# A change to a kernel

A Trainium2 kernel in raw Bass. Each change is traced through the code before it is run; then its result is given, and at the end why.

## The inputs

From the reference program:

~~~python
kernel_name = 'mk_decoder_postln_d1_seqx_r4_542f23'
~~~

The reference program's inputs, by name, type and shape:

~~~text
x: float32 [8, 512, 256]
ctx_1024: float32 [8, 512, 256]
L0_attn_Wqkv: float32 [256, 768]
L0_attn_Wout: float32 [256, 256]
L0_xattn_w_q: float32 [256, 256]
L0_xattn_b_q: float32 [256]
L0_xattn_w_k: float32 [256, 256]
L0_xattn_b_k: float32 [256]
L0_xattn_w_v: float32 [256, 256]
L0_xattn_b_v: float32 [256]
L0_xattn_w_o: float32 [256, 256]
L0_xattn_b_o: float32 [256]
L0_ffn_gate_w: float32 [8, 256]
L0_ffn_we_gate: float32 [8, 256, 256]
L0_ffn_we_up: float32 [8, 256, 256]
L0_ffn_we_down: float32 [8, 256, 256]
L0_ffn_ws_gate: float32 [512, 256]
L0_ffn_ws_up: float32 [512, 256]
L0_ffn_ws_down: float32 [256, 512]
~~~

## The kernel

This version passes the check below. Parts that the changes do not touch are left out, as marked.

~~~python
import concourse.bass as bass
from concourse import mybir
from contextlib import ExitStack
from dataclasses import dataclass, field
import numpy as np
F32 = mybir.dt.float32
F32R = mybir.dt.float32r
ALU = mybir.AluOpType
ACT = mybir.ActivationFunctionType
AX = mybir.AxisListType
P = 128
B, T, D = 8, 512, 256
H, HD = 16, 16
TT = T // P
FC = D // P
HG = 4
NG = H // HG
HM = H // FC
NSC, RING = 3, 4
# ... lines 20 to 27 left out
SIDE = 64
NPROD = 3 * HD
HI, LO = 0, 1
SLOTS = 4
# ... lines 32 to 34 left out
SELF, CROSS = 0, 1
# ... lines 36 to 68 left out
C5 = {
# ... lines 70 to 72 left out
    12: [("xt", 0, 7)], 13: [("nm1", 0, 6)], 14: [("xt", 1, 7)], 15: [("cq", 0, 7)],
}
C6 = {
    0: [("ck", 0, 7)], 1: [("nm1", 1, 6), ("ot1", 0, 5)], 2: [("ot1", 1, 5), ("cq", 1, 7)],
    3: [("ot1", 2, 5), ("ck", 1, 7)], 4: [("ot1", 3, 5), ("cv", 0, 7)], 5: [("nm1", 2, 6), ("cv", 1, 7)], 7: [("nt1", 0, 5)],
# ... lines 78 to 87 stand in the diff
SPLIT = ("q", "k", "ck", "cq", "xt", "nt0", "nt1", "nm0", "nm1", "x", "c")
def exists(b):
    return not isinstance(b, int) or 0 <= b < B
# ... lines 91 to 93 left out
class Half:
# ... lines 95 to 119 left out
    def ring_users(self):
        users = []
        for s in range(STEPS):
            turn = self.maxima(s)
# ... lines 124 to 130 left out
    def owners(self):
        last = self.before.owners() if self.before else [None] * RING
# ... lines 133 to 145 left out
    return kind in PER and kind not in ("x", "c")
def job_at(kind):
    return NM_AT if kind in ("nm0", "nm1") else JOB_AT
# ... lines 149 to 155 left out
        before = (CROSS, b - 3) if exists(b - 3) else (SELF, b - 1)
    else:
        before = (SELF, b + LAG) if exists(b + LAG) else (CROSS, b - 1)
    return alive(before)
def values_room(inst):
    return 2 if isinstance(inst[1], int) and inst in ((SELF, 1), (CROSS, B - 2)) else inst[0]
# ... lines 162 to 165 left out
def first(k, before=None):
    cur, nxt, prv = alive((SELF, k)), alive((CROSS, k - 2)), alive((CROSS, k - 3))
    return Half("first", shifted(TASKS[FIRST], k), before, cur, nxt, prv, alive((SELF, k - 1)), prv,
                k=k, loads={2: [("x", k + 1), ("xin", k)]}, cross={1: (k - 2, 0), 6: (k - 2, 1)},
                stacks=stacks_of(cur, nxt, prv), result={14: k - 3}, clear=k)
def second(k, before=None):
# ... lines 172 to 174 left out
def before_loop():
    lead = first(-1)
    lead.loads, lead.clear = {0: [("x", 0)]}, None
    own = second(-1, lead)
    own.loads = {8: [("x", 1)]}
    own.table = {**own.table, 11: [("x", 0, 1)], 15: [("q", 0, 1)]}
    s0, s1, s2, c0 = (SELF, 0), (SELF, 1), (SELF, 2), (CROSS, 0)
    own0 = Half("own0", S0, own, s0, s1, None, None, None, loads={2: [("xin", 0), ("x", 2)]}, own={3: (1, 0), 7: (1, 1)},
                stacks=stacks_of(s0, s1, None), clear=0)
    own1 = Half("own1", S1, own0, s1, s2, s0, None, s0, loads={2: [("c", 0)], 11: [("xin", 1)]}, own={3: (2, 0), 7: (2, 1)},
                stacks=stacks_of(s1, s2, s0), clear=1)
    own2 = Half("own2", S2, own1, s2, c0, s1, s0, s1, loads={2: [("x", 3)], 11: [("xin", 2)]}, cross={1: (0, 0), 6: (0, 1)},
                stacks=stacks_of(s2, c0, s1), clear=2)
# ... lines 188 to 190 left out
def behind_loop():
    s7, c4, c5, c6, c7 = (SELF, B - 1), (CROSS, B - 4), (CROSS, B - 3), (CROSS, B - 2), (CROSS, B - 1)
    seventh = first(B - 1, second(B - 2))
    seventh.table = {**seventh.table, **shifted(S7, B - 1)}
# ... lines 195 to 203 stand in the diff
    return b * PER[kind] + n + 1
def upto_x1b(b):
    return b * (TT + 1) + TT
def wait_alone(eng, s, value, met, least):
# ... lines 208 to 245 stand in the diff
        mv = sb("mv", [P, TT, 2])
        rstd = sb("rstd", [P, TT, 1])
# ... lines 248 to 254 left out
        x2_rows = x2[0:B * T, :].rearrange("(i t p) d -> i p t d", t=TT, p=P)
        raw_w = [sem("raw_w0"), sem("raw_w1")]
        w_hi, w_ready, consts = sem("w_hi"), sem("w_ready"), sem("consts")
        consts_dma = sem("consts_dma")
        in_sem = {n: sem(f"{n}_in") for n in ("x", "c", "xin")}
        job_done = {k: sem(f"{k}_done") for k in PER if k not in ("x", "c")}
        read = {k: sem(f"{k}_read") for k in job_done}
        hi_done = {k: sem(f"{k}_hi") for k in SPLIT}
        lo_done = {k: sem(f"{k}_lo") if k in ("q", "k", "x", "c") else read[k] for k in SPLIT}
        sin_done = {k: sem(f"{k}_sin") for k in ("q", "k")}
        roped = {k: sem(f"{k}_roped") for k in ("q", "k")}
        self_out = [sem(f"self_out{m}") for m in range(FC)]
        cross_out = [sem(f"cross_out{m}") for m in range(FC)]
        stack_in = [[sem(f"stack_in{a}{g}") for g in range(NG)] for a in range(2)]
        smax_done, max_done, st_done, exp_done, pv_done, oev_done = (
            [sem(f"{n}{a}") for a in range(2)] for n in ("smax", "max", "st", "exp", "pv", "oev"))
# ... lines 271 to 277 stand in the diff
                half(h)
            with eng.Fori(3, B - 1) as k:
                half(first(k, second(k - 1)))
                half(second(k, first(k)))
            for h in behind_loop():
# ... lines 283 to 288 stand in the diff
        def place_of(n):
            g, u, i = n // (HG * TT), n // TT % HG, n % TT
# ... lines 291 to 296 left out
        def _(sp):
            for a in (SELF, CROSS):
                sp.dma_start(staged_w(a), w_att[:, :, columns(a)]).then_inc(raw_w[a], 16)
            sp.dma_start(trig[:, :, :], tables).then_inc(consts_dma, 16)
            sp.dma_start(bcol[:, :, :], b_cols).then_inc(consts_dma, 16)
            sp.dma_start(bo[:, :], bo_rows).then_inc(consts_dma, 16)
            def mrows(a, b, g):
                sp.wait_ge(read[f"nm{a}"], upto(f"nm{a}", b, g))
                for part in (HI, LO):
                    for par in range(2):
                        row, of = SIDE * par + NPROD + part, slice(2 * TT * par, 2 * TT * par + 2 * TT)
# ... lines 308 to 310 left out
            def stack(inst, before, g):
# ... lines 312 to 319 left out
                for r, (qp, kp) in enumerate(((HI, HI), (HI, LO), (LO, HI))):
                    for s, part in ((0, qp), (1, kp)):
                        src = (hbm_cross if a else hbm_self)[m, rows, 2 * s + part, :]
                        for par in range(2):
                            row = SIDE * par + HD * r
                            sp.dma_start(qk[row:row + HD, s, 2 * g:2 * g + 2, :].bitcast(F32),
                                         src.rearrange("(h y d) t -> y d h t", y=2, d=HD)[par]).then_inc(stack_in[a][g], 16)
            def stacked(a, b, m):
                if isinstance(b, int) and b:
                    for g in (2 * m, 2 * m + 1):
# ... lines 330 to 337 stand in the diff
                        sp.wait_ge(lo_done["x"], upto("x", b - 1, 0))
                    sp.dma_start(raw[:, :, :], xT[b, :, :, :]).then_inc(in_sem["x"], 16)
                elif name == "c":
                    if exists(b + LAG):
                        wait_alone(sp, lo_done["x"], upto("x", b + LAG, 0), consts_dma, 48)
                    else:
                        sp.wait_ge(lo_done["c"], upto("c", b - 1, 0))
                    sp.dma_start(raw[:, :, :], cT[b, :, :, :]).then_inc(in_sem["c"], 16)
                else:
                    if exists(b - 1):
                        wait_alone(sp, read["w0"], upto("w0", b - 1, 1), consts_dma, 48)
                    sp.dma_start(xin[:, :, :], x[b, :, :, :]).then_inc(in_sem["xin"], 16)
            def half(h):
# ... lines 351 to 354 left out
                for s in range(STEPS):
# ... lines 356 to 372 left out
                    if s == 10 and h.clear is not None:
                        sp.dma_start(shares[h.clear, :, :, :], zeros[:, :].unsqueeze(1).to_broadcast([P, CLEAR, ROW])) \
                            .then_inc(cleared, 16)
                        for rows in spare_rows:
                            sp.dma_start(rows[h.clear, :, :, :],
                                         zeros[0:SPARE_P, 0:D].unsqueeze(1).to_broadcast([SPARE_P, SPARE_A, D])) \
                                .then_inc(cleared, 16)
                    if s in h.result and exists(h.result[s]):
                        b = h.result[s]
                        wait_alone(sp, ln_done[CROSS], b * TT + TT, consts_dma, 48)
                        sp.dma_start(x2_rows[b, :, :, :], res[:, :, :]).then_inc(x2_out, 16)
# ... lines 384 to 390 stand in the diff
            nc.gpsimd.memset(ident[:, :], 0.0).then_inc(consts, 1)
            pool.wait_ge(consts, 1)
# ... lines 393 to 403 left out
            def split_lo(kind, b, n, out, value, high):
                pool.wait_ge(hi_done[kind], upto(kind, b, n))
                nc.gpsimd.tensor_tensor(out, value, high.bitcast(F32), ALU.subtract).then_inc(lo_done[kind], 1)
            def half(h):
                for s in range(STEPS):
                    for kind, n, b in h.table.get(s, []):
                        if kind in ("q", "k"):
                            c = 0 if kind == "q" else 1
                            pool.wait_ge(read[kind], upto(kind, b, n))
                            nc.gpsimd.tensor_tensor(rot[:, c, :], rot[:, c, :], trig[:, 1, :], ALU.mult) \
                                .then_inc(sin_done[kind], 1)
                            pool.wait_ge(sin_done[kind], upto(kind, b, n))
                            nc.gpsimd.tensor_tensor(cosq[:, c, :], cosq[:, c, :], rot[:, c, :], ALU.add) \
                                .then_inc(roped[kind], 1)
                        if kind in ("qf", "kf"):
                            c = 0 if kind == "qf" else 1
# ... lines 420 to 426 stand in the diff
                            pool.wait_ge(mv_done[a], b * TT + 2 * n + 2)
                            nc.gpsimd.tensor_tensor(rstd[:, at, :], mv[:, at, 1:2], eps[:, at, :], ALU.add) \
# ... lines 429 to 451 left out
        def _(act):
# ... lines 453 to 459 left out
            def split_hi(kind, b, n, out, value, bias=None):
                if kind in job_done and kind not in ("q", "k"):
                    act.wait_ge(job_done[kind], upto(kind, b, n))
                if bias is None:
                    ins = nc.scalar.activation(out, value, ACT.Copy)
                else:
                    ins = nc.scalar.activation(out, value, ACT.Identity, bias=bias)
                ins.then_inc(hi_done[kind], 1)
# ... lines 468 to 485 left out
            def task(kind, n, b, slot):
# ... lines 487 to 494 left out
                if kind in ("v", "cv"):
# ... lines 496 to 500 left out
                    act.wait_ge(job_done[kind], upto(kind, b, n))
                    nc.scalar.activation(va[:, room, 2 * n:2 * n + 2, :, 0:HD],
                                         bank(slot).rearrange("p (t h d) -> p t h d", t=2, h=H),
                                         ACT.Copy).then_inc(read[kind], 1)
                if kind == "x":
# ... lines 506 to 512 stand in the diff
                if kind in ("ln0", "ln1"):
                    normalize(kind, n, b)
                if kind == "ck":
                    stage_free(b, n)
                    split_hi(kind, b, n, stage[:, n, 2, :], bank(slot), bcol[:, 1, n:n + 1])
                if kind == "cq":
                    stage_free(b, n)
                    split_hi(kind, b, n, stage[:, n, 0, :], bank(slot), bcol[:, 0, n:n + 1])
                if kind == "nt1":
                    room_free((CROSS, b))
                    split_hi(kind, b, n, nf[:, HI, n, :], bank(slot), bcol[:, 2, n:n + 1])
# ... lines 524 to 530 stand in the diff
                a = int(kind[2])
                if a == SELF and n == 0:
                    wait_done(act, job_done["xt"], "xt", b - 1, 1)
                    if exists(b - 1):
                        act.wait_ge(x1b_done, upto_x1b(b - 1))
# ... lines 536 to 575 left out
        def _(dve):
# ... lines 577 to 583 left out
            def split_lo(kind, b, n, out, high, value, bias=None):
                dve.wait_ge(hi_done[kind], upto(kind, b, n))
                if bias is None:
                    ins = nc.vector.tensor_tensor(out, value, high.bitcast(F32), ALU.subtract)
                else:
                    ins = nc.vector.scalar_tensor_tensor(out=out, in0=value, scalar=bias, in1=high.bitcast(F32),
                                                         op0=ALU.add, op1=ALU.subtract)
                ins.then_inc(read[kind], 1)
            def maximum(inst, before, n, slot):
                (a, b), g = inst, n // (HG * TT)
                par, pair, c = place_of(n)
# ... lines 595 to 603 left out
            def task(kind, n, b, slot):
                if kind in ("q", "k"):
# ... lines 606 to 614 left out
                    dve.wait_ge(job_done[kind], upto(kind, b, n))
                    nc.vector.tensor_tensor(cosq[:, c, :], bank(slot), trig[:, 0, :], ALU.mult)
                    nc.vector.stream_shuffle(rot[:, c, :], bank(slot), [p ^ 1 for p in range(32)]) \
                        .then_inc(read[kind], 1)
                if kind == "ck":
                    split_lo(kind, b, n, stage[:, n, 3, :], stage[:, n, 2, :], bank(slot), bcol[:, 1, n:n + 1])
                if kind == "cq":
                    split_lo(kind, b, n, stage[:, n, 1, :], stage[:, n, 0, :], bank(slot), bcol[:, 0, n:n + 1])
                if kind == "nt0":
# ... lines 624 to 630 stand in the diff
                             bank(slot)[0:HG * TT, 0:P])
                if kind in ("ot0", "ot1"):
                    a = int(kind[2])
                    heads = bank(slot).rearrange("p (h e) -> p h e", h=H)
                    if n == 0:
                        before = previous((a, b))
                        if before:
                            dve.wait_ge(job_done[f"nt{before[0]}"], upto(f"nt{before[0]}", before[1], 1))
                    dve.wait_ge(job_done[kind], upto(kind, b, n))
                    nc.vector.reciprocal(rden[:, n, :], heads[:, :, HD]).then_inc(rden_done[a], 1)
                    dve.wait_ge(rden_done[a], upto(kind, b, n))
# ... lines 642 to 647 left out
                        dve.wait_ge(in_sem["xin"], b * 16 + 16)
# ... lines 649 to 666 left out
            def half(h):
                slots = h.slots
                for s in range(STEPS):
                    turn = h.maxima(s)
# ... lines 671 to 683 left out
        def _(pe):
# ... lines 685 to 713 left out
            def turn(n, slot, src):
                for t in range(TT):
                    ins = nc.tensor.transpose(bank(slot)[:, P * t:P * t + P], src[:, t, P * n:P * n + P], ident[:, :])
                return ins
            def job(kind, n, b, slot):
# ... lines 719 to 724 left out
                elif kind == "cq":
                    pe.wait_ge(lo_done["xt"], upto("xt", b, 1))
                    ins = by_feature(kind, n, slot, xg)
                elif kind in ("ot0", "ot1"):
                    pe.wait_ge(oev_done[int(kind[2])], b * NG + NG)
                    for g in range(NG):
                        ins = nc.tensor.transpose(bank(slot)[:, P * g:P * g + P], ot[:, g, P * n:P * n + P], ident[:, :])
                elif kind in ("nt0", "nt1"):
                    a = kind[2]
                    pe.wait_ge(read[f"ot{a}"], upto(f"ot{a}", b, TT - 1))
                    ins = turn(n, slot, on)
                elif kind in ("w0", "w1"):
# ... lines 737 to 742 stand in the diff
                else:
                    a = int(kind[2])
                    pe.wait_ge(max_done[a], b * NMAX + (n + 1) * HG * TT)
                    ins = nc.tensor.transpose(bank(slot)[0:HG * TT, 0:P], nm[:, n % 2, :], ident[:, :])
                ins.then_inc(job_done[kind], 1)
            def scores_max(inst, n, slot):
                (a, b), g = inst, n // (HG * TT)
                par, pair, c = place_of(n)
# ... lines 751 to 784 left out
            def half(h):
# ... lines 786 to 795 left out
                for s in range(STEPS):
                    turn = h.maxima(s)
# ... lines 798 to 812 left out
NE = 8
NSHARED = 2
EXPERTS = list(range(NE, NE + NSHARED)) + list(range(NE))
NX = len(EXPERTS)
I = 256
# ... lines 818 to 822 left out
NCH = CAP // CH
# ... lines 824 to 836 left out
HELD = 3
EARLY = 2
JOBS = [(i, 0) for i in range(B)] + [(i, 1) for i in range(B - EARLY, B)] + [(i, 1) for i in range(B - EARLY)]
LATE = B + EARLY
MARGIN = 4
MOMENTS_AT = {(12, 0): 0, (12, 1): 1, (13, 0): 2, (13, 1): 3, (14, 0): 4, (15, 0): 5, (15, 1): 6}
# ... lines 843 to 856 stand in the diff
        before = sb("before", [P, P], BF16)
# ... lines 858 to 862 left out
        warm = sb("warm", [P, 2, B])
# ... lines 864 to 870 stand in the diff
        ym = sb("ym", [P, MARGIN, TT, D])
# ... lines 872 to 880 left out
        scat = sb("scat", [P, HELD, 2, TT], U32)
        sel = sb("sel", [P, TT + 1, NE], BF16)
        carry = sb("carry", [P, 1, NE])
        xs = sb("xs", [P, NCH, CT, ROW])
        cw = sb("cw", [P, KEPT, CT, 1])
# ... lines 886 to 895 stand in the diff
        ps_dn = ctx.enter_context(nc.psum_tensor("ps_dn", [P, 2, T], F32))
        ps_t = ctx.enter_context(nc.psum_tensor("ps_t", [P, 2, T], F32))
        logits = ps_t[:, 1, 0:TT * NE].rearrange("p (t e) -> p t e", t=TT)
        counts = ps_t[:, 1, P:P + (TT + 1) * NE].rearrange("p (t e) -> p t e", e=NE)
        w_in = [sem("w_in0"), sem("w_in1")]
        wg_in, idx_in = sem("wg_in"), sem("idx_in")
        w_hi, w_lo, consts, ready = sem("we_hi"), sem("we_lo"), sem("consts2"), sem("ready")
        x_in = [sem(f"x2_in{q}") for q in range(HELD)]
        xt_done, xhi_done, xlo_done = sem("xt2_done"), sem("xhi_done"), sem("xlo_done")
        logits_done, shift_done, exp_done, step_done, cnt_done = (
            sem("logits_done"), sem("shift_done"), sem("rexp_done"), sem("step_done"), sem("cnt_done"))
        gu_done, silu_done, h_done, hhi_done, hlo_done = (
            sem("gu_done"), sem("silu_done"), sem("h_done"), sem("hhi_done"), sem("hlo_done"))
        dn_done, ym_done = sem("dn_done"), sem("ym_done")
        sums_out = [sem("sums_out0"), sem("sums_out1")]
        scattered = [sem(f"scattered{q}") for q in range(HELD)]
        xs_in = [sem(f"xs_in{c}") for c in range(NCH)]
        picked = sem("picked")
        added = [sem(f"added{c}") for c in range(NCH)]
        even_in = [sem(f"even_in{s}") for s in range(3)]
        odd_in = [sem(f"odd_in{n}") for n in range(HELD)]
# ... lines 917 to 923 stand in the diff
            if not (isinstance(value, int) and value <= 0):
                eng.wait_ge(s, value)
        def by_pairs(eng, count, body, unit=1):
# ... lines 927 to 950 left out
        def split_next(kk, j):
# ... lines 952 to 955 left out
            par = (j // NCH + 1) % 2
            return n, par, (kk + 1 if par else kk + 2) + 1
        even_rows = sums[0:TOKENS, :].rearrange("(i t p) d -> i p t d", t=TT, p=P)
        odd_rows = x2[0:TOKENS, :].rearrange("(i t p) d -> i p t d", t=TT, p=P)
        @block.sync
        def _(sp):
            def load_block(i):
                sp.dma_start(xin[:, i % HELD, :, 0:D], odd_rows[i]).then_inc(x_in[i % HELD], 16)
# ... lines 964 to 984 stand in the diff
                    load_weights(i + 3, EXPERTS[i + 3])
            def load_chunk(g, c):
                sp.dma_start(xs[:, c, :, :], slots_x[g]).then_inc(xs_in[c], 16)
            for i in range(B - HELD, B):
                sp.wait_ge(scattered[i % HELD], PER_BLOCK * (i // HELD + 1))
# ... lines 990 to 1030 left out
        def _(pool):
# ... lines 1032 to 1036 left out
            nc.gpsimd.memset(xin[:, :, :, D:ROW], 0.0).then_inc(consts, 1)
# ... lines 1038 to 1042 left out
                                    base=0, pattern=[[1, P]], channel_multiplier=-1).then_inc(consts, 1)
            pool.wait_ge(consts, 9)
# ... lines 1045 to 1050 stand in the diff
                        nc.gpsimd.indirect_dma_start(
                            rows_x, bass.IndirectOffsetOnAxis(ap=scat[:, q, c, t:t + 1], axis=0), xin[:, q, t, :],
# ... lines 1053 to 1087 left out
                nc.gpsimd.tensor_tensor(shift[:, q, :, :], shift[:, q, :, :], rstd[:, q, :, :], ALU.mult) \
                    .then_inc(rstd_done, 1)
# ... lines 1090 to 1103 stand in the diff
            def scores(i):
                act.wait_ge(shift_done, i + 1)
# ... lines 1106 to 1113 left out
            def h_hi(j, c):
# ... lines 1115 to 1120 left out
                nc.scalar.activation(hf[:, j % 2, HI, c, :], h[:, c, :], ACT.Copy).then_inc(hhi_done, 1)
            def keep(j):
                for pair in range(2):
                    act.wait_ge(dn_done, of_job(j, pair))
                    if pair == 0 and MARGIN <= j < B + MARGIN:
# ... lines 1126 to 1143 stand in the diff
                h_hi(i, 1)
                if i + 1 < B:
# ... lines 1146 to 1171 left out
            def chunk(kk, j):
# ... lines 1173 to 1188 left out
                if nxt:
                    n, par, loaded = nxt
# ... lines 1191 to 1210 left out
                        norm(NORM_AT[j, c])
            for n in range(6, B):
# ... lines 1213 to 1221 stand in the diff
                dve.wait_ge(w_hi, n + 2)
                nc.vector.tensor_tensor(weights[at][:, LO, :, :, :].rearrange("p a f i -> p (a f i)"),
                                        wraw[:, par, :, :, :].rearrange("p a f i -> p (a f i)"),
# ... lines 1225 to 1236 stand in the diff
            mx, total_e, inv, top1, j1, top2, j2, den = (r4[:, k, :, :] for k in range(8))
            shifted, e, s, eq, cand, rest, pos, past, weight = (r32[:, k, :, :] for k in range(9))
# ... lines 1239 to 1307 left out
            def h_lo(j, c):
                dve.wait_ge(hhi_done, of_job(j, c))
                nc.vector.tensor_tensor(hf[:, j % 2, LO, c, :], h[:, c, :], hf[:, j % 2, HI, c, :].bitcast(F32),
# ... lines 1311 to 1320 stand in the diff
                product(i, 1)
                h_lo(i, 1)
                place(i)
                if 1 <= i < 4:
                    split_lo(i, i % 2, i)
# ... lines 1326 to 1348 left out
            def chunk(kk, j):
# ... lines 1350 to 1361 left out
                if nxt:
                    n, par, loaded = nxt
# ... lines 1364 to 1396 left out
        def _(pe):
# ... lines 1398 to 1403 left out
                                               stop=(n == len(pairs) - 1 and k == len(parts) - 1))
                return ins
# ... lines 1406 to 1412 stand in the diff
                ins.then_inc(xt_done, 1)
            def count(i):
                pe.wait_ge(step_done, i * ROUTE_STEPS + SELECTED)
                nc.tensor.matmul(counts[:, :, :], before[:, :], sel[:, :, :], start=True, stop=False)
                for d in range(1, TT + 1):
                    ins = nc.tensor.matmul(counts[:, d:, :], ones[:, :], sel[:, 0:TT + 1 - d, :], start=False,
                                           stop=(d == TT))
                ins.then_inc(cnt_done, 1)
            def gate_up(j, c):
                i, n = JOBS[j]
                for kind in range(2):
                    read = h_done if kind else silu_done
# ... lines 1425 to 1431 left out
            def down(j):
                i, n = JOBS[j]
                pe.wait_ge(hlo_done, of_job(j, IC - 1))
                for pair in range(2):
                    if j == LATE:
                        pe.wait_ge(ym_done, out_of_chunk(CHUNKS - 2 + pair, CT - 1))
                    else:
                        if j > B + MARGIN:
                            pe.wait_ge(total_done, 2 * (j - 1 - B) + pair + 1)
                        else:
                            after(pe, ym_done, out_of_job(j - 1, pair) if j else 0)
                    for half in range(2):
                        t = P * (2 * pair + half)
                        ins = products(ps_dn[:, pair, D * half:D * half + D],
                                       [(lambda a, c=c: hf[:, j % 2, a, c, t:t + P], lambda b, c=c: weights[n][:, b, 2, c, :])
# ... lines 1447 to 1473 stand in the diff
            def chunk_turn(g, p, c, e):
                pe.wait_ge(xs_in[c], 16 * (e + 1))
                if is_chunk(g - 2):
                    pe.wait_ge(xlo_done, TURNS + g - 1)
                else:
                    pe.wait_ge(xlo_done, TURNS)
# ... lines 1480 to 1527 left out
            down(NJ - 1)
# ... lines 1529 to 1539 stand in the diff
        return np.ascontiguousarray(a.reshape(a.shape[0], TT, P, D).transpose(0, 2, 1, 3))
    def by_feature(a):
        return np.ascontiguousarray(a.transpose(0, 2, 1).reshape(a.shape[0], FC, P, T).transpose(0, 2, 1, 3))
# ... lines 1543 to 1554 left out
    w_moe = np.ascontiguousarray(np.stack([gate, up, down], axis=1).reshape(NX, 3, FC, P, I).transpose(0, 3, 1, 2, 4))
# ... lines 1556 to 1568 left out
def kernel(**inputs):
# ... lines 1570 to 1575 left out
    scratch = {n: nc.dram_tensor(n, s, F32, kind="Internal").ap() for n, s in SCRATCH.items()}
# ... lines 1577 to 1580 left out
~~~

## The check

Each version is built for the chip and then run in the instruction-level simulator with its race detector on. The run must end, and the outputs must be finite and agree with the reference within bounds. A version can fail by a data race, a semaphore race, a deadlock, NaN or inf, wrong values, a read of memory that it has not written, or a refusal by the build. The simulator fills memory that was never written with NaN and refuses most reads of bytes that still belong to an earlier tile.

## Change 1, to the kernel above

~~~diff
--- before.py
+++ after.py
@@ -78,10 +78,12 @@
     8: [("nt1", 1, 5)], 9: [("nm1", 3, 6), ("w1", 0, 5)], 10: [("w1", 1, 5)], 11: [("ln1", 0, 5)], 12: [("ln1", 1, 5)],
     13: [("nm1", 0, 7)], 14: [("x1b", 0, 7)],
 }
+AHEAD = 3
 C7 = {
-    1: [("nm1", 1, 7), ("ot1", 0, 6)], 2: [("ot1", 1, 6)], 3: [("ot1", 2, 6)], 4: [("ot1", 3, 6)], 5: [("nm1", 2, 7)],
-    7: [("nt1", 0, 6)], 8: [("nt1", 1, 6)], 9: [("nm1", 3, 7), ("w1", 0, 6)], 10: [("w1", 1, 6)], 11: [("ln1", 0, 6)], 12: [("ln1", 1, 6)],
-    14: [("x1b", 0, 8)],
+    0: [("c", 0, B)], 1: [("nm1", 1, 7), ("ot1", 0, 6)], 2: [("ot1", 1, 6)], 3: [("ot1", 2, 6)], 4: [("ot1", 3, 6)],
+    5: [("nm1", 2, 7), ("c", 0, B + 1)], 6: [("xt", 0, B), ("c", 0, B + 2)], 7: [("nt1", 0, 6)], 8: [("nt1", 1, 6)],
+    9: [("nm1", 3, 7), ("w1", 0, 6)], 10: [("w1", 1, 6)], 11: [("xt", 1, B), ("ln1", 0, 6)], 12: [("xt", 0, B + 1), ("ln1", 1, 6)],
+    13: [("xt", 1, B + 1)], 14: [("xt", 0, B + 2), ("x1b", 0, 8)], 15: [("xt", 1, B + 2)],
 }
 PER = {"q": 2, "k": 2, "v": 2, "ck": 2, "cv": 2, "xt": 2, "cq": 2, "nt0": 2, "nt1": 2, "w0": 2, "w1": 2,
        "ot0": TT, "ot1": TT, "nm0": NG, "nm1": NG, "x": 1, "c": 1}
@@ -195,9 +197,10 @@
     seventh.loads[2].append(("c", B - 2))
     fifth = Half("cross5", C5, seventh, c5, c6, s7, c4, s7, loads={2: [("c", B - 1)]}, cross={1: (B - 2, 0), 6: (B - 2, 1)},
                  stacks=stacks_of(c5, c6, s7))
-    sixth = Half("cross6", C6, fifth, c6, c7, c5, s7, c5, cross={1: (B - 1, 0), 6: (B - 1, 1)},
+    sixth = Half("cross6", C6, fifth, c6, c7, c5, s7, c5, loads={9: [("ahead", 0)], 12: [("ahead", 1), ("ahead", 2)]},
+                 cross={1: (B - 1, 0), 6: (B - 1, 1)},
                  stacks=stacks_of(c6, c7, c5), result={14: B - 3})
-    last = Half("cross7", C7, sixth, c7, None, c6, c5, c6, stacks={0: (c7, c6, 3)}, result={14: B - 2})
+    last = Half("cross7", C7, sixth, c7, None, c6, c5, c6, loads={0: [("ahead", 3)]}, stacks={0: (c7, c6, 3)}, result={14: B - 2})
     post = Half("post", shifted(TASKS[FIRST], B + 2), last, None, None, c7, c6, c7, result={14: B - 1})
     return [seventh, fifth, sixth, last, post]
 def upto(kind, b, n):
@@ -208,38 +211,40 @@
     value = value if isinstance(value, int) else eng.snap(eng.to_reg(value))
     eng.wait_ge(met, least)
     eng.wait_ge(s, value)
-def attention_phase(nc, x, xT, cT, w_att, tables, b_cols, bo_rows, x2, hbm_self, hbm_cross, slots_x, sums):
+def attention_phase(nc, x, xT, cT, w_att, tables, b_cols, bo_rows, x2, hbm_self, hbm_cross, slots_x, sums,
+                    w_first, x2_out, rooms):
+    expert_rooms, block_rooms, raw_rooms = rooms
     with ExitStack() as ctx:
         def sb(name, shape, dt=F32):
             return ctx.enter_context(nc.sbuf_tensor(name, shape, dt))
         def sem(name):
             return ctx.enter_context(nc.semaphore(name))
+        stage = sb("stage", [P, FC, SLOTS, T], F32R)
+        nf = sb("nf", [P, 2, FC, T], F32R)
+        ot = sb("ot", [P, NG, T])
+        x1 = sb("x1", [P, TT, D])
+        xf = sb("xf", [P, 2, FC, T], F32R)
+        cf = sb("cf", [P, 2, FC, T], F32R)
+        xg = sb("xg", [P, 2, FC, T], F32R)
+        qk = sb("qk", [P, 2, H // 2, T], F32R)
+        on = sb("on", [P, TT, D])
+        res = sb("res", [P, TT, D])
+        raw = sb("raw", [P, FC, T])
+        cosq = sb("cosq", [P, 2, T])
         w = sb("w", [P, 2, FC, NW], F32R)
         ident = sb("ident", [P, P])
         trig = sb("trig", [P, 2, T])
         bcol = sb("bcol", [P, 3, FC])
         bo = sb("bo", [P, D])
         xin = sb("xin", [P, TT, D])
-        raw = sb("raw", [P, FC, T])
-        xf = sb("xf", [P, 2, FC, T], F32R)
-        cf = sb("cf", [P, 2, FC, T], F32R)
-        nf = sb("nf", [P, 2, FC, T], F32R)
-        xg = sb("xg", [P, 2, FC, T], F32R)
-        ot = sb("ot", [P, NG, T])
-        on = sb("on", [P, TT, D])
-        res = sb("res", [P, TT, D])
         rot = res[:, :, :].rearrange("p (a u) d -> p a (u d)", a=2)
-        cosq = sb("cosq", [P, 2, T])
         shift = sb("shift1", [P, TT, 1])
         mone = sb("mone1", [P, TT, 1])
-        stage = sb("stage", [P, FC, SLOTS, T], F32R)
-        qk = sb("qk", [P, 2, H // 2, T], F32R)
         va = sb("va", [P, 3, TT, H, 2 * HD])
         prob = sb("prob", [P, 2, HG, T])
         nm = sb("nm", [P, 2, HG * TT])
         mst = sb("mst", [HG * TT, 2, 2, P], F32R)
         rden = sb("rden", [P, TT, H])
-        x1 = sb("x1", [P, TT, D])
         x1b = sb("x1b", [P, TT, D])
         x1c = sb("x1c", [P, TT, D])
         st6 = sb("st6", [P, TT, 6])
@@ -271,7 +276,7 @@
         mrow_in = [[sem(f"mrow_in{a}{g}") for g in range(2)] for a in range(2)]
         rden_done, stat_done, mv_done, var_done, rstd_done, ln_done = (
             [sem(f"{n}{a}") for a in range(2)] for n in ("rden", "stat", "mv", "var", "rstd", "ln"))
-        x1b_done, x2_out, cleared = sem("x1b_done"), sem("x2_out"), sem("cleared")
+        x1b_done, cleared = sem("x1b_done"), sem("cleared")
         block = ctx.enter_context(nc.Block())
         def every_period(eng, half):
             for h in before_loop():
@@ -283,6 +288,10 @@
                 half(h)
         def bank(slot):
             return ps_ring[:, slot, :]
+        def is_ahead(b):
+            return isinstance(b, int) and b >= B
+        def rows_ahead(i):
+            return (xin[:, :, :], trig[:, :, :].rearrange("p a (u d) -> p (a u) d", d=D), x1[:, :, :])[i]
         def wait_done(eng, s, kind, b, n):
             if exists(b):
                 eng.wait_ge(s, upto(kind, b, n))
@@ -330,8 +339,27 @@
                         sp.wait_ge(stack_in[a][g], b * 192)
             spare_rows = [rows[B * T:, :].rearrange("(k p a) d -> k p a d", k=B, p=SPARE_P) for rows in (sums, x2)]
             shares = slots_x.rearrange("g p t d -> (g p t) d").rearrange("(k p a) d -> k p a d", k=B, p=P)
+            def load_ahead(n):
+                if n == 0:
+                    sp.wait_ge(lo_done["c"], upto("c", B - 1, 0))
+                    sp.wait_ge(lo_done["k"], upto("k", B - 1, 1))
+                    sp.wait_ge(lo_done["q"], upto("q", B - 1, 1))
+                    sp.dma_start(raw_rooms[:, 0, :, :, :], w_first).then_inc(in_sem["c"], 16)
+                else:
+                    if n == 1:
+                        sp.wait_ge(read["w0"], upto("w0", B - 1, 1))
+                        sp.wait_ge(x2_out, AHEAD * 16)
+                    if n == 2:
+                        sp.wait_ge(roped["k"], upto("k", B - 1, 1))
+                        sp.wait_ge(roped["q"], upto("q", B - 1, 1))
+                    if n == 3:
+                        sp.wait_ge(x1b_done, upto_x1b(B - 1))
+                        sp.wait_ge(job_done["xt"], upto("xt", B - 1, 1))
+                    sp.dma_start(rows_ahead(n - 1), x2_rows[n - 1, :, :, :]).then_inc(in_sem["xin"], 16)
             def load(name, b):
-                if name == "x":
+                if name == "ahead":
+                    load_ahead(b)
+                elif name == "x":
                     if exists(b - 3):
                         wait_alone(sp, lo_done["c"], upto("c", b - 3, 0), consts_dma, 48)
                     elif b:
@@ -384,7 +412,7 @@
                     if s in h.stacks and h.stacks[s][0]:
                         stack(*h.stacks[s])
             every_period(sp, half)
-            sp.wait_ge(x2_out, B * 16)
+            sp.wait_ge(x2_out, (B - 1) * 16)
             sp.wait_ge(cleared, 3 * B * 16)
         @block.gpsimd
         def _(pool):
@@ -420,7 +448,10 @@
                             split_lo(kind[0], b, n, stage[:, n, 2 * c + LO, :], cosq[:, c, :], stage[:, n, 2 * c, :])
                         if kind == "x":
                             split_lo("x", b, 0, xf[:, LO, :, :], raw[:, :, :], xf[:, HI, :, :])
-                        if kind == "c":
+                        if kind == "c" and is_ahead(b):
+                            split_lo("c", b, 0, expert_rooms[:, 0, LO, b - B, :, :], raw_rooms[:, 0, b - B, :, :],
+                                     expert_rooms[:, 0, HI, b - B, :, :])
+                        elif kind == "c":
                             split_lo("c", b, 0, cf[:, LO, :, :], raw[:, :, :], cf[:, HI, :, :])
                         if kind in ("w0", "w1"):
                             a, at = int(kind[1]), slice(2 * n, 2 * n + 2)
@@ -506,7 +537,12 @@
                     act.wait_ge(in_sem["x"], b * 16 + 16)
                     wait_done(act, job_done["v"], "v", b - 1, 1)
                     split_hi("x", b, 0, xf[:, HI, :, :], raw[:, :, :])
-                if kind == "c":
+                if kind == "c" and is_ahead(b):
+                    act.wait_ge(in_sem["c"], B * 16 + 16)
+                    for m in range(FC):
+                        act.wait_ge(cross_out[m], B * 16)
+                    split_hi("c", b, 0, expert_rooms[:, 0, HI, b - B, :, :], raw_rooms[:, 0, b - B, :, :])
+                elif kind == "c":
                     act.wait_ge(in_sem["c"], b * 16 + 16)
                     wait_done(act, job_done["cv"], "cv", b - 1, 1)
                     split_hi("c", b, 0, cf[:, HI, :, :], raw[:, :, :])
@@ -524,7 +560,7 @@
                 if kind == "nt0":
                     room_free((SELF, b))
                     split_hi(kind, b, n, nf[:, HI, n, :], bank(slot))
-                if kind == "xt":
+                if kind == "xt" and not is_ahead(b):
                     wait_done(act, job_done["cq"], "cq", b - 1, 1)
                     split_hi(kind, b, n, xg[:, HI, n, :], bank(slot))
             def normalize(kind, n, b):
@@ -624,7 +660,13 @@
                     split_lo(kind, b, n, nf[:, LO, n, :], nf[:, HI, n, :], bank(slot))
                 if kind == "nt1":
                     split_lo(kind, b, n, nf[:, LO, n, :], nf[:, HI, n, :], bank(slot), bcol[:, 2, n:n + 1])
-                if kind == "xt":
+                if kind == "xt" and is_ahead(b):
+                    for of in ("v", "cv", "cq"):
+                        dve.wait_ge(job_done[of], upto(of, B - 1, 1))
+                    dve.wait_ge(job_done[kind], upto(kind, b, n))
+                    nc.vector.tensor_copy(block_rooms[:, b - B, HI, n, :], bank(slot)).then_inc(hi_done[kind], 1)
+                    split_lo(kind, b, n, block_rooms[:, b - B, LO, n, :], block_rooms[:, b - B, HI, n, :], bank(slot))
+                elif kind == "xt":
                     split_lo(kind, b, n, xg[:, LO, n, :], xg[:, HI, n, :], bank(slot))
                 if kind in ("nm0", "nm1"):
                     split_lo(kind, b, n, mst[:, n % 2, LO, :], mst[:, n % 2, HI, :],
@@ -737,6 +779,9 @@
                     a = kind[1]
                     pe.wait_ge(lo_done[f"nt{a}"], upto(f"nt{a}", b, 1))
                     ins = by_token(kind, n, slot, nf)
+                elif kind == "xt" and is_ahead(b):
+                    pe.wait_ge(in_sem["xin"], (b + 1) * 16)
+                    ins = turn(n, slot, rows_ahead(b - B))
                 elif kind == "xt":
                     pe.wait_ge(ln_done[SELF], b * TT + TT)
                     ins = turn(n, slot, x1)
@@ -843,14 +888,21 @@
 NORM_AT = {(12, 1): 0, (13, 0): 1, (13, 1): 2, (14, 0): 3, (14, 1): 4, (15, 1): 5}
 SPARE_P = 32
 SPARE_A = CAP // (B * SPARE_P)
-def moe_phase(nc, x2, slots_x, sums, w_moe, w_gate, index, numbers, out):
+ROOMS = {"we": [3, 2, 3, FC, I], "x2f": [B, 2, FC, T], "weraw": [2, 3, FC, I]}
+def rooms_ahead(nc):
+    with ExitStack() as ctx:
+        return [ctx.enter_context(nc.sbuf_tensor(name, [P] + ROOMS[name], F32 if name == "weraw" else F32R)) for name in ROOMS]
+def moe_phase(nc, x2, slots_x, sums, w_moe, w_gate, index, numbers, out, x2_out, rooms):
     with ExitStack() as ctx:
         def sb(name, shape, dt=F32):
             return ctx.enter_context(nc.sbuf_tensor(name, shape, dt))
+        expert_rooms, xf, wraw = rooms
+        sums_room = sb("totals", [P, 9, TT, D])
+        for name in ("x2f", "weraw"):
+            sb("held_" + name, [P] + ROOMS[name])
         def sem(name):
             return ctx.enter_context(nc.semaphore(name))
         w1 = sb("we1", [P, 2, 3, FC, I], F32R)
-        wraw = sb("weraw", [P, 2, 3, FC, I])
         wg = sb("wg", [P, 2, FC, NE], F32R)
         wgraw = sb("wgraw", [P, FC, NE])
         ident = sb("ident2", [P, P])
@@ -864,7 +916,6 @@
         xin = sb("x2in", [P, HELD, TT, ROW])
         tok = sb("tok", [P, TT, 1])
         spare = sb("spare", [P, NCH, CT, 1])
-        xf = sb("x2f", [P, B, 2, FC, T], F32R)
         sg = sb("sg", [P, 2, T])
         h = sb("h", [P, 2, T])
         hf = sb("hf", [P, 2, 2, IC, T], F32R)
@@ -886,10 +937,8 @@
         extra = sb("extra", [P, CT, 1])
         dest = sb("dest", [P, KEPT, CT], U32)
         ys = sb("ys", [P, NCH, CT, D])
-        with nc.sbuf_tensor("we", [P, 3, 2, 3, FC, I], F32R) as shared_room:
-            w0, w2, w3 = (shared_room[:, k, :, :, :, :] for k in range(3))
+        w0, w2, w3 = (expert_rooms[:, k, :, :, :, :] for k in range(3))
         weights = (w0, w1[:, :, :, :, :], w2, w3)
-        sums_room = sb("totals", [P, 9, TT, D])
         def total(n):
             return sums_room[:, n, :, :]
         ps_gu = ctx.enter_context(nc.psum_tensor("ps_gu", [P, 4, T], F32))
@@ -917,7 +966,7 @@
         both_done, total_done, moments_done, rstd_done, norm_done = (
             sem("both_done"), sem("total_done"), sem("moments_done"), sem("rstd2d"), sem("norm_done"))
         out_done = sem("out_done")
-        TURNS, NJ = B * FC, len(JOBS)
+        TURNS, NJ = (B - AHEAD) * FC, len(JOBS)
         PER_BLOCK = 16 * 2 * TT
         block = ctx.enter_context(nc.Block())
         def after(eng, s, value):
@@ -964,21 +1013,21 @@
             def load_weights(n, expert):
                 sp.dma_start(wraw[:, n % 2, :, :, :], w_moe[expert]).then_inc(w_in[n % 2], 16)
             sp.dma_start(wgraw[:, :, :], w_gate).then_inc(wg_in, 16)
-            load_block(0)
-            load_weights(0, EXPERTS[0])
             sp.dma_start(idx[:, :, :, :], index).then_inc(idx_in, 16)
             sp.dma_start(tok[:, :, :], numbers[:, 0:TT, :]).then_inc(idx_in, 16)
             sp.dma_start(spare[:, :, :, :].rearrange("p c t o -> p (c t) o"), numbers[:, TT:, :]).then_inc(idx_in, 16)
+            load_block(0)
+            load_weights(1, EXPERTS[1])
             load_block(1)
-            load_weights(1, EXPERTS[1])
             load_block(2)
-            sp.wait_ge(w_lo, 1)
             load_weights(2, EXPERTS[2])
             for i in range(B):
                 sp.wait_ge(ym_done, out_of_job(i, 1))
                 sp.dma_start(even_rows[i], ym[:, i % MARGIN, :, :]).then_inc(sums_out[i % 2], 16)
                 if i + HELD < B:
                     sp.wait_ge(scattered[i % HELD], PER_BLOCK * (i // HELD + 1))
+                    if i + HELD == B - 1:
+                        sp.wait_ge(x2_out, B * 16)
                     load_block(i + HELD)
                 if i < 3:
                     sp.wait_ge(w_lo, i + 2)
@@ -1045,6 +1094,8 @@
             rows_x = slots_x.rearrange("g p t d -> (g p t) d")
             for i in range(B):
                 q = i % HELD
+                if i < AHEAD:
+                    pool.wait_ge(x_in[q], 16)
                 pool.wait_ge(step_done, (i + 1) * ROUTE_STEPS)
                 for t in range(TT):
                     for c in range(2):
@@ -1090,14 +1141,14 @@
         @block.scalar
         def _(act):
             act.wait_ge(wg_in, 16)
-            nc.scalar.activation(wg[:, HI, :, :], wgraw[:, :, :], ACT.Copy).then_inc(w_hi, 1)
+            nc.scalar.activation(wg[:, HI, :, :], wgraw[:, :, :], ACT.Copy).then_inc(w_hi, 2)
             def split_hi(at, par, loaded):
-                act.wait_ge(w_in[par], 16 * loaded)
+                act.wait_ge(w_in[par], 16 * (loaded - 1 + par))
                 nc.scalar.activation(weights[at][:, HI, :, :, :].rearrange("p a f i -> p (a f i)"),
                                      wraw[:, par, :, :, :].rearrange("p a f i -> p (a f i)"),
                                      ACT.Copy).then_inc(w_hi, 1)
             def x_hi(i, f):
-                act.wait_ge(xt_done, i * FC + f + 1)
+                act.wait_ge(xt_done, (i - AHEAD) * FC + f + 1)
                 nc.scalar.activation(xf[:, i, HI, f, :], ps_t[:, 0, :], ACT.Copy).then_inc(xhi_done, 1)
             def table(function, i):
                 nc.scalar.activation(warm[:, int(function == ACT.Exp), i:i + 1], eps[:, 0, :], function)
@@ -1126,18 +1177,15 @@
                         act.wait_ge(sums_out[j % 2], 16 * ((j - MARGIN) // 2 + 1))
                     nc.scalar.activation(ym[:, j % MARGIN, 2 * pair:2 * pair + 2, :].rearrange("p t d -> p (t d)"),
                                          ps_dn[:, pair, :], ACT.Copy).then_inc(ym_done, 1)
-            for f in range(FC):
-                x_hi(0, f)
-            split_hi(0, 0, 1)
             act.wait_ge(consts, 9)
             table(ACT.Exp, 0)
             scores(0)
             table(ACT.Silu, 0)
             for i in range(B):
-                if i + 1 < B:
+                if AHEAD <= i + 1 < B:
                     x_hi(i + 1, 0)
                 gate(i, 0)
-                if i + 1 < B:
+                if AHEAD <= i + 1 < B:
                     x_hi(i + 1, 1)
                 h_hi(i, 0)
                 gate(i, 1)
@@ -1213,9 +1261,9 @@
                 norm(n)
         @block.vector
         def _(dve):
-            nc.vector.memset(sel[:, TT, :], 0.0)
+            nc.vector.memset(sel[:, TT, :], 0.0).then_inc(w_lo, 1)
             nc.vector.memset(carry[:, :, :], 0.0).then_inc(ready, 1)
-            dve.wait_ge(w_hi, 1)
+            dve.wait_ge(w_hi, 2)
             nc.vector.tensor_tensor(wg[:, LO, :, :], wgraw[:, :, :], wg[:, HI, :, :].bitcast(F32), ALU.subtract) \
                 .then_inc(ready, 1)
             def split_lo(at, par, n):
@@ -1225,12 +1273,9 @@
                                         weights[at][:, HI, :, :, :].rearrange("p a f i -> p (a f i)").bitcast(F32),
                                         ALU.subtract).then_inc(w_lo, 1)
             def x_lo(i, f):
-                dve.wait_ge(xhi_done, i * FC + f + 1)
+                dve.wait_ge(xhi_done, (i - AHEAD) * FC + f + 1)
                 nc.vector.tensor_tensor(xf[:, i, LO, f, :], ps_t[:, 0, :], xf[:, i, HI, f, :].bitcast(F32),
                                         ALU.subtract).then_inc(xlo_done, 1)
-            for f in range(FC):
-                x_lo(0, f)
-            split_lo(0, 0, 0)
             dve.wait_ge(ready, 2)
             dve.wait_ge(idx_in, 48)
             v = nc.vector
@@ -1311,10 +1356,10 @@
                                         ALU.subtract).then_inc(hlo_done, 1)
             choose(0)
             for i in range(B):
-                if i + 1 < B:
+                if AHEAD <= i + 1 < B:
                     x_lo(i + 1, 0)
                 product(i, 0)
-                if i + 1 < B:
+                if AHEAD <= i + 1 < B:
                     x_lo(i + 1, 1)
                 h_lo(i, 0)
                 take_counts(i)
@@ -1406,7 +1451,7 @@
             def turn(i, f):
                 if f == 0:
                     pe.wait_ge(x_in[i % HELD], 16 * (i // HELD + 1))
-                after(pe, xlo_done, i * FC + f)
+                after(pe, xlo_done, (i - AHEAD) * FC + f)
                 for t in range(TT):
                     ins = nc.tensor.transpose(ps_t[:, 0, P * t:P * t + P], xin[:, i % HELD, t, P * f:P * f + P],
                                               ident[:, :])
@@ -1447,27 +1492,26 @@
                                         for c in range(IC)])
                     ins.then_inc(dn_done, 1)
             def score(i):
-                pe.wait_ge(xlo_done, i * FC + FC)
+                after(pe, xlo_done, (i - AHEAD) * FC + FC)
                 after(pe, ready, i + 2)
                 for t in range(TT):
                     ins = products(logits[:, t, :],
                                    [(lambda a, f=f, t=t: xf[:, i, a, f, P * t:P * t + P], lambda b, f=f: wg[:, b, f, :])
                                     for f in range(FC)])
                 ins.then_inc(logits_done, 1)
-            for f in range(FC):
-                turn(0, f)
             pe.wait_ge(ready, 2)
             score(0)
             for i in range(B):
-                if i + 1 < B:
+                if AHEAD <= i + 1 < B:
                     turn(i + 1, 0)
-                if i == 0:
-                    pe.wait_ge(w_lo, 1)
                 gate_up(i, 0)
-                count(i)
-                if i + 1 < B:
+                if i:
+                    count(i)
+                if AHEAD <= i + 1 < B:
                     turn(i + 1, 1)
                 gate_up(i, 1)
+                if i == 0:
+                    count(i)
                 if i + 1 < B:
                     score(i + 1)
                     down(i)
@@ -1529,11 +1573,15 @@
 SCRATCH = {"x2": [TOKENS + CAP, D], "hbm_self": [FC, P, SLOTS, T], "hbm_cross": [FC, P, SLOTS, T],
            "slots_x": [CHUNKS, P, CT, ROW], "sums": [TOKENS + CAP, D]}
 def program(nc, ap, scratch, out):
+    with ExitStack() as ctx:
+        x2_out, rooms = ctx.enter_context(nc.semaphore("x2_out")), rooms_ahead(nc)
+        phases(nc, ap, scratch, out, x2_out, rooms)
+def phases(nc, ap, scratch, out, x2_out, rooms):
     attention_phase(nc, ap["x"], ap["xT"], ap["cT"], ap["w_att"], ap["tables"], ap["b_cols"], ap["bo_rows"],
                     scratch["x2"], scratch["hbm_self"], scratch["hbm_cross"], scratch["slots_x"],
-                    scratch["sums"])
+                    scratch["sums"], ap["w_moe"][EXPERTS[0]], x2_out, rooms)
     moe_phase(nc, scratch["x2"], scratch["slots_x"], scratch["sums"], ap["w_moe"], ap["w_gate"], ap["index"],
-              ap["numbers"], out)
+              ap["numbers"], out, x2_out, rooms)
 def layout(inp):
     f = {k: np.asarray(v) for k, v in inp.items()}
     def by_token(a):
~~~

### Trace

1. Hunks in order.
- C7 gains `("c",0,B..B+2)` and six `xt` jobs with b = 8, 9, 10.
- `cross6` and `cross7` gain `ahead` loads.
- SBUF order in attention changes, and `rooms` and an outer `x2_out` come in.
- `load_ahead` uses `in_sem["c"]` and `in_sem["xin"]`.
- The end wait on `x2_out` drops to (B-1)*16.
- Pool, ACT, DVE and PE get ahead branches.
- `rooms_ahead` names three rooms. MoE puts `totals` first and holds the other two.
- MoE loads, `w_hi` and `w_lo` change, `TURNS`, turn and score counts move by AHEAD, and `count(0)` moves behind `gate_up(0,1)`.

2. Do the rooms overlay what the waits protect? Bytes per partition:
- `we` is 3*2*3*2*256*4 = 36864, `x2f` is 65536 and `weraw` is 12288. They cover [0,36864), [36864,102400) and [102400,114688).
- Attention: `stage` 16384, `nf` 8192, `ot` 8192 and `x1` 4096 end at 36864.
- `xf`, `cf` and `xg`, 8192 each, end at 61440. `qk` ends at 94208, `on` at 98304 and `res` at 102400.
- `raw` ends at 106496 and `cosq` at 110592.

The pairs match: block rooms 0, 1, 2 are `xf`, `cf`, `xg`. Expert room 0, 12288 bytes, lies in `stage`. `raw_rooms[:,0]`, 6144 bytes, is `raw` plus `cosq[:,0]`.

3. Who still uses those bytes?
- The weight load waits for `lo_done` of c, k and q of B-1. These are the last readers of `raw` and `cosq`, since each low half follows its high half.
- The expert split waits `cross_out[m] >= B*16`. The last stores are issued in `cross6` at steps 1 and 6, before C7 step 0. Pool's low half follows `hi_done`.
- The block rooms wait `job_done` of v, cv and cq of B-1, the last PE readers of the three tensors.

Each overlay is ordered.

4. Weights: `in_sem["c"]` has eight loads and then one more, and ACT waits B*16+16 = 144. That load comes after `lo_done["c"]` of B-1, so nothing else is in flight on the semaphore. The shapes [P,FC,I] agree. Pool has only SBUF operands, which is legal.

5. `xt` ahead: ACT is skipped. DVE copies the bank to the HI room with `hi_done`, and `split_lo` waits on it and increments `read`. For b=8, n=0 that is 17, reached by DVE after ACT's sixteen, which DVE has already waited for. One PSUM tensor input per DVE instruction is legal. PE reuses the bank after `read`. Whether `Half` keeps entries with b >= B stands in left-out lines, but C7 already held `("x1b",0,8)`.

6. Sources of the transposes: `xin`, `trig` and `x1`.
- `xin` waits `read["w0"]` of 7 and `x2_out` 48.
- `trig` waits both `roped`.
- `x1` waits `x1b_done` 39 and `job_done["xt"]` 16.

By C6 step 12 results beyond block 2 have been stored. The x1b body is partly unseen, but the same count guards `normalize`. The buffers are free when written.

7. Is their arrival told apart? All three loads do `.then_inc(in_sem["xin"], 16)`. The earlier total is 8*16 = 128. C6 step 12 issues ahead 1 and ahead 2 one after the other. Ahead 2's waits are on ropes finished long before, so nothing waits for ahead 1 to land. Ahead 3 at C7 step 0 waits on x1b and xt of 7, not on `in_sem["xin"]` either. PE for b=8 waits `(b+1)*16` = 144 and then reads `xin`.

If the two loads were still in flight at that wait, 144 could be made of ahead 2's sixteen increments, or of a mix such as 8 and 8. The Trainium skill's DMA page states that sixteen engines finish independently, that completion is not FIFO per issuing engine, and that two DMAs in flight on one semaphore let a wait pass early. The wait for b=9 at 160 would have the same trouble if ahead 3 were still in flight. Ordinary `xin` loads did not: each waits `read["w0"]` of the block before, which follows the wait on its load.

8. Does anything else order ahead 1 before the PE read? Between C6 step 12 and C7 step 6 there is much work, but no printed wait names `in_sem["xin"]`. `x2_out` and `stack_in` count other transfers; whether a wait on them also covers ahead 1 is not followed here. Time is not an order, so the suspicion stays open.

A doubt about the checker: in `keep(4)` ACT waits `sums_out[0]` >= 16 while stores 0 and 2 both count there, and no printed wait on `sums_out[0]` stands between the two. That version passes, so the detector may take one queue's DMAs as ordered, or judge by actual overlap. Ahead 1 and 2 do overlap, being issued back to back.

9. The last store: attention ends at `x2_out` 112, with the store of block 7 perhaps still reading `res`. In MoE `res` is the second half of block room 7, written by `x_lo(7)`. It follows PE's turn 7, which follows `load_block(7)`, issued at i=4 after `sp.wait_ge(x2_out, B * 16)`. Both the DRAM read and the SBUF overwrite are closed. `totals` fills [0,36864) and the held tensors keep other MoE data out of the rooms.

10. MoE counts.
- `TURNS` = 5*2 = 10. Turn 3 waits xlo 0, which is skipped; `score(3)` waits 2, and scores 0 to 2 skip.
- `w_in[0]` now has load 2 first: `loaded` 2 gives 16*(2-1+0) = 16. `w_in[1]` with `loaded` 1 gives 16.
- `w_hi`: 2 from the gate, then 3 for n=1, equal to n+2. `w_lo`: 1 from the memset keeps the old offsets.
- Load 2 into `wraw` half 0 needs no wait, because its reader was in the first phase.
- Pool waits `x_in[q]` 16 for blocks 0 to 2, replacing the order that came through PE.

11. `then_inc(w_hi, 2)` on an activation: the Trainium skill's overview gives compute semaphores steps of 1. It names no refusal, and whether the builder accepts 2 cannot be read here. A build risk remains.

12. Does moving `count(0)` lock? DVE runs choose(0), product(0,0), h_lo(0,0), take_counts(0). PE runs both gate_ups and then count. The first use of the four `ps_gu` banks should need no previous reader, though lines 1425 to 1431 are left out. `count(0)` waits on `step_done` from choose(0). No cycle shows.

13. Weighing: overlays, counts and the late store hold. The one suspicion left open is `in_sem["xin"]`, where a wait of 144 could be met by either of two transfers if they were unordered. The forecast is a semaphore race on it, tempered by the `sums_out` precedent. The step of 2 in `w_hi` ranks behind as a possible refusal.

Verdict before the run: it fails with a semaphore race (chance of passing: 45 in 100).

### Result

The version passed the check. It also gave the right result on a Trainium2 chip.

## Why change 1 passed

A near version failed with a data race:

~~~text
RaceCondition: Single-core race (core 0)
READ(x2in) without proper synchronization with prior op WRITE(x2in) that updates x2_in0 to 16, but this READ only waited on x2_in0 >= 0. Both are SDMA packets (numbered per (queue, engine) ring, over the whole run, in the order their producers registered them): prior is packets on HWDGE queue of SP (qSPDynamicHW) engines 0,1,2,3,4,5,6,7,8,9,10,11,12,13,14,15 (#1125 on engine 0); current is packets on SWDGE queue 0 (qPoolDynamic) engines 0,1,2,3,4,5,6,7,8,9,10,11,12,13,14,15 (#0 on engine 0): different DMA queues, and nothing but a waited semaphore orders packets across queues. Remedy: wait the [cut]
[cut]
~~~

From that version to this one:

~~~diff
--- before.py
+++ after.py
@@ -1095,4 +1095,6 @@
             for i in range(B):
                 q = i % HELD
+                if i < AHEAD:
+                    pool.wait_ge(x_in[q], 16)
                 pool.wait_ge(step_done, (i + 1) * ROUTE_STEPS)
                 for t in range(TT):
~~~

The place closest to breaking is the token scatter. Before the change PE's `turn` waited `x_in[i % HELD]` for every block, and `xt_done`, the high and low halves, the score and `step_done` carried that order to Pool. Blocks 0 to 2 now get their `xf` in attention and `score(0)` to `score(2)` skip the `xlo_done` wait. `step_done` therefore no longer shows that `load_block` has filled `xin[:, q, t, :]`, which the indirect DMA reads.

`pool.wait_ge(x_in[q], 16)` under `if i < AHEAD` restores it. Each `x_in[q]` has had only its first load then, as the second waits for `scattered`, so 16 means that load is complete. Blocks 3 to 7 keep the route through `turn`.

The near version lacks just these two lines. Its message pairs the WRITE of `x2in` that takes `x2_in0` to 16, on SP's HWDGE queue, with a READ on the SWDGE queue that waited only for `x2_in0 >= 0`: block 0's load against its scatter. The rule is the message's and the DMA page's: only a waited completion semaphore orders DMAs across queues.

The trace in hindsight. The forecast was wrong. Steps 7, 8 and 13 made a fault of ahead 1 and ahead 2 sharing `in_sem["xin"]`. Step 7 said 144 could come from ahead 2's sixteen increments alone. If both run on 16 engines, as 128-partition tiles do, each engine's strongly ordered increment for ahead 2 lands after ahead 1's, so that is false. A mix such as 8 and 8 is possible by the DMA page only while both are in flight at PE's wait.

The checker accepts it; the near message speaks only of different queues. The passing version still has this shared count; one right chip run does not show it safe in every run.

Step 8 had a clue, `sums_out[0]` with two stores counted in the passing kernel; the forecast let it count only as a tempering and leaned on an unchecked reading, that the detector judges by actual overlap. Step 10 named the decisive Pool wait correctly but gave it one line. Step 11's doubt fell: `then_inc(w_hi, 2)` built and ran.

To carry over. When a change removes an engine's wait on a load for some blocks, check every other reader of that buffer, above all a DMA on another queue, for a wait it had only through the removed chain. Before making a fault of a count that two loads share, follow the other waits that the reader has passed: one may already show that both loads have landed.
